# A change to a kernel

A Trainium2 kernel in raw Bass. Each change is traced through the code before it is run; then its result is given, and at the end why.

## The inputs

From the reference program:

~~~python
kernel_name = 'mk_adj_ffn_d2_adj_r2_713ed9'
~~~

The reference program's inputs, by name, type and shape:

~~~text
x: float32 [2048, 128]
adj: int32 [2048, 2048]
L0_gnn_W_gcn: float32 [127, 127]
L0_gnn_W_att: float32 [128, 128]
L0_gnn_a_att: float32 [256, 1]
L0_ffn_weight: float32 [128, 128]
L0_ffn_bias: float32 [128]
L1_gnn_W: float32 [128, 128]
L1_gnn_a: float32 [256, 1]
L1_ffn_Wq_pk: float32 [128, 1024]
L1_ffn_pk_keys: float32 [2, 128, 8, 64]
L1_ffn_Wq: float32 [128, 1024]
L1_ffn_keys_table: float32 [131072, 128]
L1_ffn_values_table: float32 [131072, 128]
L1_ffn_Wo: float32 [1024, 128]
~~~

## The kernel

This version passes the check below. Parts that the changes do not touch are left out, as marked.

~~~python
from contextlib import ExitStack
import concourse.bass as bass
from concourse import mybir
F32 = mybir.dt.float32
BF16 = mybir.dt.bfloat16
I32 = mybir.dt.int32
U32 = mybir.dt.uint32
ALU = mybir.AluOpType
ACT = mybir.ActivationFunctionType
X = mybir.AxisListType.X
P = 128
N = 2048
T = N // P
D = 128
G = 4
GT = T // G
GC = N // G
HEADS = 8
NKEY = 128
TOPK = 16
DK = D // 2
NKV = NKEY * NKEY
QSCALE = float(D) ** -0.5
LN_EPS = 1e-5
# ... lines 25 to 28 left out
MIN_NORM = 1e-15
LNS_EPS = 1e-8
ALPHA = 0.2
# ... lines 32 to 41 stand in the diff
    def __init__(self):
        self.n = 0
    def one(self):
        self.n += 1
        return 1
def build(nc, x_d, adj_d, wg_d, watt_d, aatt_d, wffn_d, bffn_d, wgat_d, agat_d, wpkq_d, pkk_d, table_d, wo_d, out_d):
    with ExitStack() as ctx:
        def sb(name, shape, dt=F32):
            return ctx.enter_context(nc.sbuf_tensor(name, shape, dt))
        def sem(name):
            return ctx.enter_context(nc.semaphore(name))
        ps = ctx.enter_context(nc.psum_tensor("ps", [P, 8, 512], F32))
        xs = sb("xs", [P, T, D])
        aT = sb("aT", [P, N])
        work = sb("work", [P, 5 * N])
        ring = sb("ring", [P, RING, TOPK, 2 * D])
# ... lines 58 to 64 left out
        hB = work[:, 3 * N:4 * N].rearrange("p (t d) -> p t d", t=T)
        s2b = work[:, 4 * N:5 * N]
        xnf, uf, hBf, xsf = work[:, 0:N], work[:, N:2 * N], work[:, 3 * N:4 * N], xs[:, :, :].rearrange("p t d -> p (t d)")
        maskb = ring[:, :, :, :].rearrange("p r k c -> p (r k c)").bitcast(BF16).rearrange("p (t n) -> p t n", t=T)
        ptg = work[:, 0:N].rearrange("p (s n) -> p s n", s=4)
# ... lines 70 to 76 left out
        ident = sb("ident", [P, P])
# ... lines 78 to 89 left out
        stats = sb("stats", [P, T, 6])
        mv = sb("mv", [P, T, 2])
# ... lines 92 to 98 left out
        rinv = sb("rinv", [P, T])
        wpkq = sb("wpkq", [P, 2 * D])
        keyd = sb("keyd", [P, 2 * NKEY])
        wo = sb("wo", [P, D])
        qpk = sb("qpk", [P, P])
        qT = sb("qT", [P, 8, P])
        sim = sb("sim", [P, 2, 2 * NKEY])
# ... lines 106 to 110 left out
        best = sb("best", [P, 2, TOPK])
# ... lines 112 to 115 left out
        rows = sb("rows", [P, RING, TOPK], U32)
        nbest = sb("nbest", [P, 2])
        wexp = sb("wexp", [P, 2, TOPK])
        wsum = sb("wsum", [P, 2])
        wrec = sb("wrec", [P, 2])
# ... lines 121 to 126 stand in the diff
        nmax = sb("nmax", [P, 2])
        psum_row = sb("psum_row", [P, 4])
        prec = sb("prec", [P, 4])
        oT = sb("oT", [P, P])
        in_x, in_w, in_wg, in_adj = sem("in_x"), sem("in_w"), sem("in_wg"), [sem(f"in_adj{i}") for i in range(3)]
        const_pool = sem("const_pool")
        wg_zero, const_ok, sign_ok = sem("wg_zero"), sem("const_ok"), sem("sign_ok")
        staged_free, dve_done, act_done = sem("staged_free"), sem("dve_done"), sem("act_done")
        to_act, from_act = sem("to_act"), sem("from_act")
        rows_ready, tr_full, tr_sb = sem("rows_ready"), sem("tr_full"), sem("tr_sb")
        mm_full, mm_read, prep_sb = sem("mm_full"), sem("mm_read"), sem("prep_sb")
        abs_ready, sgn_ready, sgn_full, sgn_sb = sem("abs_ready"), sem("sgn_ready"), sem("sgn_full"), sem("sgn_sb")
        t_ready, v_ready, lr_ready = sem("t_ready"), sem("v_ready"), sem("lr_ready")
        p_ready, p_used, pt_full, pt_sb = sem("p_ready"), sem("p_used"), sem("pt_full"), sem("pt_sb")
        hp_full, hp_free = sem("hp_full"), sem("hp_free")
# ... lines 142 to 147 stand in the diff
        gathered = [[sem(f"gathered{i}_{q}") for q in range(QUARTERS)] for i in range(RING)]
        slot_free = sem("slot_free")
        kv_full, kt_full, kt_sb = sem("kv_full"), sem("kt_full"), sem("kt_sb")
        s_full, nmax_full, prob_full = sem("s_full"), sem("nmax_full"), sem("prob_full")
        ot_full, ot_sb, proj_full, bank1_free = sem("ot_full"), sem("ot_sb"), sem("proj_full"), sem("bank1_free")
        out_ready, out_done = sem("out_ready"), sem("out_done")
        block = ctx.enter_context(nc.Block())
        @block.sync
        def _(sp):
            sp.dma_start(xs[:, :, :], x_d.rearrange("(t p) d -> p t d", p=P)).then_inc(in_x, 16)
# ... lines 158 to 161 left out
            def load_head(h):
                sp.dma_start(wpkq[:, :], wpkq_d[h]).then_inc(head_in, 16)
                sp.dma_start(keyd[0:DK, 0:NKEY], pkk_d[h, 0:DK, :]).then_inc(head_in, 16)
                sp.dma_start(keyd[DK:2 * DK, NKEY:2 * NKEY], pkk_d[h, DK:2 * DK, :]).then_inc(head_in, 16)
# ... lines 166 to 211 left out
        def _(dve):
# ... lines 213 to 217 left out
            def ask():
                dve.wait_ge(from_act, 1)
                dve.sem_inc(from_act, -1)
            def layernorm(to_turn=True):
                dve.wait_ge(dve_done, c.n)
                for t in range(T):
                    v.bn_stats(stats[:, t, :], xs[:, t, :]).then_inc(dve_done, c.one())
                dve.wait_ge(dve_done, c.n)
                for t in range(T):
                    v.bn_aggr(mv[:, t, :], stats[:, t, :]).then_inc(dve_done, c.one())
                dve.wait_ge(dve_done, c.n)
                v.tensor_scalar(S[0], mv[:, :, 1], LN_EPS, None, ALU.add).then_inc(to_act, 1)
                ask()
                v.reciprocal(S[2], S[1]).then_inc(dve_done, c.one())
                dve.wait_ge(dve_done, c.n)
                v.tensor_tensor(S[1], S[0], S[2], ALU.mult).then_inc(dve_done, c.one())
                dve.wait_ge(dve_done, c.n)
                v.tensor_tensor(S[1], S[1], S[2], ALU.mult).then_inc(dve_done, c.one())
                dve.wait_ge(dve_done, c.n)
                v.tensor_scalar(S[1], S[1], -0.5, 1.5, ALU.mult, ALU.add).then_inc(dve_done, c.one())
                dve.wait_ge(dve_done, c.n)
                v.tensor_tensor(S[2], S[2], S[1], ALU.mult).then_inc(dve_done, c.one())
                dve.wait_ge(dve_done, c.n)
                for t in range(T):
                    ins = v.tensor_scalar(xn[:, t, :], xs[:, t, :], mv[:, t, 0:1], S[2][:, t:t + 1],
                                         ALU.subtract, ALU.mult)
                    if to_turn and t % GT == GT - 1:
                        ins.then_inc(rows_ready, 1)
                    else:
                        ins.then_inc(dve_done, c.one())
                dve.wait_ge(dve_done, c.n)
# ... lines 249 to 328 left out
            def masked(layer, t):
                if layer == 0:
                    dve.wait_ge(in_adj[t % 3], 16 * (t // 3 + 1))
                    v.tensor_scalar(maskb[:, t, :], staged[:, t % 3, :], 0.0, MASK_FILL, ALU.is_le, ALU.mult).then_inc(dve_done, c.one())
                    dve.wait_ge(dve_done, c.n)
                    dve.sem_inc(staged_free, 1)
                slots = ROW_SLOTS[layer]
                if t >= slots:
                    dve.wait_ge(p_used, 1)
                    dve.sem_inc(p_used, -1)
                v.tensor_tensor_reduce(prow_of(layer, t), s2b[:, :], maskb[:, t, :], 1.0, LOWEST,
                                            ALU.add, ALU.max, mrow[:, t:t + 1]).then_inc(dve_done, c.one())
                if layer == 1 and t > 0:
                    leaky(t - 1)
                dve.wait_ge(dve_done, c.n)
                col = slice(t, t + 1)
                if layer == 0:
                    v.tensor_tensor(mq[:, col], mrow[:, col], s1[:, col], ALU.add).then_inc(dve_done, c.one())
                    dve.wait_ge(dve_done, c.n)
                    v.tensor_tensor(nb[:, col], s1[:, col], mq[:, col], ALU.subtract).then_inc(t_ready, 1)
                else:
                    dve.sem_inc(t_ready, 1)
                    v.tensor_tensor(mq[:, col], mrow[:, col], s1[:, col], ALU.add).then_inc(dve_done, c.one())
                    dve.wait_ge(dve_done, c.n)
# ... lines 353 to 384 stand in the diff
                    v.tensor_scalar(xnf[:, cols], uf[:, cols], 0.0, None, ALU.min).then_inc(to_act, 1)
                for g in range(G):
                    cols = slice(g * GC, (g + 1) * GC)
                    ask()
                    v.scalar_tensor_tensor(hBf[:, cols], xnf[:, cols], -1.0, uf[:, cols], ALU.add, ALU.max).then_inc(dve_done, c.one())
                dve.wait_ge(dve_done, c.n)
            dve.wait_ge(in_w, 16 * 7)
            dve.wait_ge(const_ok, 1)
            for layer in range(2):
                v.tensor_scalar(a2b[:, layer, :], ones[:, :], avec[:, layer, 1:2], None, ALU.mult).then_inc(dve_done, c.one())
            v.scalar_tensor_tensor(wabs[:, :], wffn[:, :], -1.0, wffn[:, :], ALU.mult, ALU.max).then_inc(dve_done, c.one())
            dve.wait_ge(dve_done, c.n)
            v.tensor_scalar(wabs[:, :], wabs[:, :], LNS_EPS, None, ALU.add).then_inc(dve_done, c.one())
# ... lines 398 to 404 stand in the diff
            ask()
            v.tensor_scalar(S[7], S[6], ARC_MIN, None, ALU.max).then_inc(dve_done, c.one())
            v.tensor_scalar(S[10], S[5], MIN_NORM, None, ALU.max).then_inc(dve_done, c.one())
            dve.wait_ge(dve_done, c.n)
            v.tensor_scalar(S[8], S[7], 1.0, None, ALU.subtract).then_inc(dve_done, c.one())
            v.reciprocal(S[11], S[10]).then_inc(dve_done, c.one())
            dve.wait_ge(dve_done, c.n)
            v.scalar_tensor_tensor(S[9], S[7], 1.0, S[8], ALU.add, ALU.mult).then_inc(to_act, 1)
            ask()
            v.tensor_tensor(S[13], S[7], S[12], ALU.add).then_inc(to_act, 1)
            ask()
            v.tensor_tensor(S[15], S[14], S[11], ALU.mult).then_inc(dve_done, c.one())
            dve.wait_ge(dve_done, c.n)
            v.tensor_tensor(xn[:, :, 1:D], hB[:, :, 1:D], bc(S[15], D - 1), ALU.mult).then_inc(to_act, 1)
            ask()
            v.tensor_scalar(hB[:, :, 1:D], xn[:, :, 1:D], 0.5, 0.5, ALU.mult, ALU.add).then_inc(dve_done, c.one())
            dve.wait_ge(dve_done, c.n)
            v.tensor_tensor(u[:, :, 1:D], hB[:, :, 1:D], hB[:, :, 1:D], ALU.mult).then_inc(dve_done, c.one())
            dve.wait_ge(dve_done, c.n)
            v.tensor_reduce(S[3], u[:, :, 1:D], X, ALU.add).then_inc(to_act, 1)
            ask()
            v.tensor_scalar(S[5], S[4], MIN_NORM, None, ALU.max).then_inc(to_act, 1)
            ask()
            v.reciprocal(S[8], S[5]).then_inc(dve_done, c.one())
            v.tensor_tensor(S[9], S[6], S[7], ALU.subtract).then_inc(dve_done, c.one())
# ... lines 430 to 433 left out
            v.tensor_tensor(u[:, :, 1:D], hB[:, :, 1:D], bc(S[10], D - 1), ALU.mult).then_inc(dve_done, c.one())
# ... lines 435 to 437 left out
            v.tensor_scalar(S[14], S[12], 1.0, None, ALU.add).then_inc(to_act, 1)
            v.tensor_tensor(xs[:, :, 1:D], xs[:, :, 1:D], u[:, :, 1:D], ALU.add).then_inc(dve_done, c.one())
            ask()
            v.tensor_tensor(xs[:, :, 0], xs[:, :, 0], S[15], ALU.add).then_inc(dve_done, c.one())
            layernorm()
            for g in range(G):
                dve.wait_ge(xT_sb, 1)
                dve.sem_inc(xT_sb, -1)
                cols = slice(g * GC, (g + 1) * GC)
                v.scalar_tensor_tensor(hT[:, cols], aT[:, cols], -1.0, aT[:, cols], ALU.mult, ALU.max).then_inc(dve_done, c.one())
                dve.wait_ge(dve_done, c.n)
                v.tensor_scalar(hT[:, cols], hT[:, cols], LNS_EPS, None, ALU.add).then_inc(abs_ready, 1)
            for g in range(G):
                dve.wait_ge(sgn_sb, 1)
                dve.sem_inc(sgn_sb, -1)
                cols = slice(g * GC, (g + 1) * GC)
                v.tensor_tensor(xnf[:, cols], ps[:, g, :], uf[:, cols], ALU.mult).then_inc(dve_done, c.one())
                dve.wait_ge(dve_done, c.n)
                v.tensor_tensor(xn[:, g * GT:(g + 1) * GT, :], xn[:, g * GT:(g + 1) * GT, :],
                                     bffn[:, :].unsqueeze(1).to_broadcast([P, GT, D]), ALU.add).then_inc(dve_done, c.one())
                dve.wait_ge(dve_done, c.n)
# ... lines 459 to 468 stand in the diff
                s = t % 2
                dve.wait_ge(sim_sb, 1)
                dve.sem_inc(sim_sb, -1)
                dve.sem_inc(sim_free, 1)
                v.max(half[:, 0, 0, 0:8], sim[:, s, 0:NKEY])
                v.max(half[:, 1, 0, 0:8], sim[:, s, NKEY:2 * NKEY]).then_inc(dve_done, c.one())
            def find_replace(t):
                s = t % 2
                for p in range(2):
                    one = sim[:, s, p * NKEY:(p + 1) * NKEY]
                    v.match_replace(simr[:, p, :], half[:, p, 0, 0:8], one, LOWEST)
                    v.max_index(pos[:, p, 0:8], half[:, p, 0, 0:8], one)
            def find_second(t):
                for p in range(2):
                    v.max(half[:, p, 0, 8:16], simr[:, p, :])
            def find_index(t):
                for p in range(2):
                    v.max_index(pos[:, p, 8:16], half[:, p, 0, 8:16], simr[:, p, :])
            def find_rows(t):
                v.tensor_copy(half[:, 0, 1, :], pos[:, 0, :])
                v.tensor_scalar(half[:, 1, 1, :], pos[:, 1, :], float(NKEY), hoff[:, 0:1], ALU.mult, ALU.add)
            def find_pairs(t):
# ... lines 491 to 497 left out
            def find_best(t):
                v.tensor_copy(cand_ps, cand[:, 1, :])
                v.max(best[:, t % 2, 0:8], cand[:, 0, :])
            def find_best_replace(t):
# ... lines 502 to 504 left out
            def find_best_second(t):
# ... lines 506 to 521 left out
            def weigh_1(t):
                dve.wait_ge(wexp_ready, 1)
                dve.sem_inc(wexp_ready, -1)
                v.reciprocal(wrec[:, t % 2:t % 2 + 1], wsum[:, t % 2:t % 2 + 1])
            def weigh_2(t):
                v.tensor_scalar(wgt[:, t % 4, :], wexp[:, t % 2, :], wrec[:, t % 2:t % 2 + 1], None, ALU.mult)
            def sum_rows(t, k):
                row, w = ring[:, t % RING, k, :], wgt[:, t % 4, k:k + 1]
# ... lines 530 to 532 left out
                return v.scalar_tensor_tensor(a, row, w, a, ALU.mult, ALU.add)
# ... lines 534 to 543 left out
            def add_out_2(t):
                if t == T - 1:
                    dve.sem_inc(wo_used, 1)
                v.scalar_tensor_tensor(xs[:, t, :], ps[:, 1, P:2 * P], prec[:, t % 4:t % 4 + 1], xs[:, t, :],
                                       ALU.mult, ALU.add).then_inc(bank1_free, 1)
            def add_sums(t):
                v.tensor_tensor(kv[:, t, :], acc[:, t % 2, :], acc_ps, ALU.add).then_inc(kv_full, 1)
            def landed(h, t, q):
                dve.wait_ge(gathered[t % RING][q], h * (16 * QK * (T // RING)) + 16 * QK * (t // RING + 1))
# ... lines 553 to 565 stand in the diff
                    f(t)
                    settle()
                look_up_5(t)
            def step(h, t, first, last):
                a = (t + AHEAD) % T
                find = not (last and t >= T - AHEAD)
                prev = not (first and t == 0)
                out = not (first and t < 2)
                weigh = not (last and t >= T - AHEAD + 1)
                if t == T - AHEAD and find:
                    v.tensor_scalar(hoff[:, :], hoff[:, :], float(NKV), None, ALU.add)
# ... lines 577 to 579 left out
                if find:
                    find_replace(a)
                if out:
                    add_out_1((t - 2) % T)
                if t == 1:
                    add_sums(0)
                    v.drain()
                if last and t == T - 1:
# ... lines 588 to 628 left out
                if find:
                    find_best_second(a)
                sum_pair(t, 14)
                settle()
                dve.sem_inc(slot_free, 1)
# ... lines 634 to 637 left out
                if t > 0:
                    add_sums(t)
                    if not find:
                        v.drain()
# ... lines 642 to 647 left out
                    look_up_4(a)
                    settle()
                    look_up_5(a)
# ... lines 651 to 665 stand in the diff
            for t in range(T):
                step(0, t, True, False)
            settle()
# ... lines 669 to 680 left out
            v.drain()
            add_out_2(T - 2)
            add_out_1(T - 1)
            v.drain()
            v.scalar_tensor_tensor(xs[:, T - 1, :], ps[:, 1, P:2 * P], prec[:, 3:4], xs[:, T - 1, :],
                                   ALU.mult, ALU.add).then_inc(out_ready, 1)
        @block.scalar
        def _(act):
# ... lines 689 to 699 left out
            def answer(out, in_, func, scale=1.0):
                act.wait_ge(to_act, 1)
                act.sem_inc(to_act, -1)
                s.activation(out, in_, func, scale=scale).then_inc(from_act, 1)
            def turned(reader):
                for g in range(G):
                    act.wait_ge(tr_full, 1)
                    act.sem_inc(tr_full, -1)
                    s.activation(aT[:, g * GC:(g + 1) * GC], ps[:, g, :], ACT.Copy).then_inc(reader, 1)
# ... lines 709 to 720 left out
            turned(tr_sb)
            act.wait_ge(in_w, 16 * 7)
            s.activation(wsgn[:, :], wffn[:, :], ACT.Sign).then_inc(sign_ok, 1)
            def prepare():
                for g in range(G):
                    act.wait_ge(hT_full, 1)
                    act.sem_inc(hT_full, -1)
                    s.activation(hT[:, g * GC:(g + 1) * GC], ps[:, g, :], ACT.Copy).then_inc(hT_sb, 1)
            def attend(layer):
                def turned_probs(n):
                    act.wait_ge(pt_full, 1)
                    act.sem_inc(pt_full, -1)
                    s.activation(ptg[:, n % 3, :], ps[:, TURN_BANKS[n % 3], :], ACT.Copy).then_inc(pt_sb, 1)
                def add_s1(t):
                    act.wait_ge(t_ready, 1)
                    act.sem_inc(t_ready, -1)
                    row = prow_of(1, t)
                    s.activation(row, row, ACT.Identity, bias=s1[:, t:t + 1]).then_inc(v_ready, 1)
                def probs(t):
                    row = prow_of(layer, t)
                    if layer == 0:
                        act.wait_ge(t_ready, 1)
                        act.sem_inc(t_ready, -1)
                    else:
                        act.wait_ge(lr_ready, 1)
# ... lines 746 to 766 stand in the diff
                answer(xnf[:, g * GC:(g + 1) * GC], xnf[:, g * GC:(g + 1) * GC], ACT.Exp)
            answer(sc[:, 5:7, :], sc[:, 3:5, :], ACT.Sqrt)
            answer(S[12], S[9], ACT.Sqrt)
            answer(S[14], S[13], ACT.Ln)
            answer(xn[:, :, 1:D], xn[:, :, 1:D], ACT.Tanh, scale=0.5)
            answer(S[4], S[3], ACT.Sqrt)
            act.wait_ge(to_act, 1)
            act.sem_inc(to_act, -1)
            s.activation(S[6], S[5], ACT.Exp)
            s.activation(S[7], S[5], ACT.Exp, scale=-1.0).then_inc(from_act, 1)
            answer(S[15], S[14], ACT.Sqrt)
            answer(S[1], S[0], ACT.Sqrt)
            turned(xT_sb)
            for g in range(G):
                act.wait_ge(abs_ready, 1)
                act.sem_inc(abs_ready, -1)
                s.activation(sgT[:, g * GC:(g + 1) * GC], aT[:, g * GC:(g + 1) * GC], ACT.Sign).then_inc(sgn_ready, 1)
            for g in range(G):
                act.wait_ge(sgn_full, 1)
                act.sem_inc(sgn_full, -1)
                s.activation(uf[:, g * GC:(g + 1) * GC], ps[:, 4 + g, :], ACT.Sign).then_inc(sgn_sb, 1)
            answer(S[1], S[0], ACT.Sqrt)
# ... lines 789 to 798 stand in the diff
                s.activation(qpk[:, :], ps[:, 2, 0:P], ACT.Copy)
                s.activation(qT[:, t % 8, :], ps[:, 2, P:2 * P], ACT.Copy, scale=QSCALE).then_inc(qp_sb, 1)
                act.wait_ge(sim_full, 1)
                act.sem_inc(sim_full, -1)
# ... lines 803 to 813 stand in the diff
                L = (t + 1) * P
                s.activation(prob[:, t % 2, 0:L], ps[:, 4:8, :].rearrange("p b n -> p (b n)")[:, 0:L], ACT.Exp,
                             bias=nmax[:, t % 2:t % 2 + 1], accum_out=psum_row[:, t % 4:t % 4 + 1]).then_inc(prob_full, 1)
            def turned_out(t, parity):
                for b in range(t // 4 + 1):
# ... lines 819 to 821 left out
                    s.activation(pts[:, (parity + b) % 2, 0:n * P], ps[:, 2 + (parity + b) % 2, 0:n * P],
                                 ACT.Copy).then_inc(pt_sb, 1)
                act.wait_ge(ot_full, 1)
                act.sem_inc(ot_full, -1)
                s.activation(oT[:, :], ps[:, 1, 0:P], ACT.Copy).then_inc(ot_sb, 1)
            def key_out(t):
                act.wait_ge(kt_full, 1)
# ... lines 829 to 838 stand in the diff
                    softmax(t - 1)
                    key_out(t)
                    turned_out(t - 1, PARITY[t - 1])
                    return
                if not (first and t == 0):
                    softmax((t - 1) % T)
# ... lines 845 to 854 stand in the diff
                for t in range(T):
                    step(t, False, False)
            for t in range(T):
# ... lines 858 to 861 left out
        def _(pe):
            m = nc.tensor
            def turn(rows_sem):
                for g in range(G):
                    pe.wait_ge(rows_sem, 1)
                    pe.sem_inc(rows_sem, -1)
                    for i in range(GT):
                        ins = m.transpose(ps[:, g, i * P:(i + 1) * P], xn[:, g * GT + i, :], ident[:, :])
                    ins.then_inc(tr_full, 1)
            pe.wait_ge(const_ok, 1)
            turn(rows_ready)
            pe.wait_ge(in_wg, 16)
            for g in range(G):
                pe.wait_ge(tr_sb, 1)
                pe.sem_inc(tr_sb, -1)
                for i in range(GT):
                    t = g * GT + i
                    ins = m.matmul(ps[:, 4 + g, i * P:(i + 1) * P], aT[:, t * P:(t + 1) * P], wg[:, :],
                                   start=True, stop=True)
                ins.then_inc(mm_full, 1)
            turn(rows_ready)
            def prepare(w, layer):
                for g in range(G):
                    pe.wait_ge(tr_sb, 1)
                    pe.sem_inc(tr_sb, -1)
                    m.matmul(ps[:, g, :], w[:, :], aT[:, g * GC:(g + 1) * GC], start=True, stop=True).then_inc(hT_full, 1)
                for g in range(G):
                    for i in range(GT):
                        t = g * GT + i
                        ins = m.matmul(ps[:, 4 + g, i * P:(i + 1) * P], aT[:, t * P:(t + 1) * P], w[:, :],
                                       start=True, stop=True)
                    ins.then_inc(h_full, 1)
                pe.wait_ge(h_sb, 1)
                pe.sem_inc(h_sb, -1)
                pe.wait_ge(hT_sb, G)
                pe.sem_inc(hT_sb, -G)
                for t in range(T):
                    ins = m.matmul(ps[:, 4, t:t + 1], hT[:, t * P:(t + 1) * P], avec[:, layer, 0:1], start=True, stop=True)
                ins.then_inc(s_full1, 1)
                for g in range(G):
                    m.matmul(ps[:, g, :], a2b[:, layer, :], hT[:, g * GC:(g + 1) * GC], start=True, stop=True).then_inc(s2_full, 1)
                pe.wait_ge(h_sb, G - 1)
                pe.sem_inc(h_sb, -(G - 1))
                pe.wait_ge(s2_sb, 1)
# ... lines 906 to 911 stand in the diff
                        pe.wait_ge(p_ready, 1)
                        pe.sem_inc(p_ready, -1)
                    row = prow_of(layer, t)
                    for i in range(4):
                        j = 4 * b + i
                        ins = m.transpose(ps[:, TURN_BANKS[n % 3], i * P:(i + 1) * P], row[:, j * P:(j + 1) * P], ident[:, :])
# ... lines 918 to 931 stand in the diff
                    if b == T // 4 - 1:
                        ins.then_inc(hp_full, 1)
                turn_probs(0)
                turn_probs(1)
                for n in range(len(blocks)):
# ... lines 937 to 944 stand in the diff
            prepare(watt, 0)
            attend(0)
            turn(rows_ready)
            pe.wait_ge(sign_ok, 1)
            for g in range(G):
# ... lines 950 to 954 left out
                for i in range(GT):
                    t = g * GT + i
                    ins = m.matmul(ps[:, 4 + g, i * P:(i + 1) * P], sgT[:, t * P:(t + 1) * P], wsgn[:, :],
                                   start=True, stop=True)
                ins.then_inc(sgn_full, 1)
# ... lines 960 to 968 stand in the diff
                    pe.sem_inc(head_in, -48)
                pe.wait_ge(sim_free, 1)
                pe.sem_inc(sim_free, -1)
                cols = aT[:, t * P:(t + 1) * P]
                m.matmul(ps[:, 2, 0:P], wpkq[:, 0:D], cols, start=True, stop=True)
                m.matmul(ps[:, 2, P:2 * P], wpkq[:, D:2 * D], cols, start=True, stop=True).then_inc(qp_full, 1)
                pe.wait_ge(qp_sb, 1)
                pe.sem_inc(qp_sb, -1)
                m.matmul(ps[:, 3, 0:2 * P], qpk[:, :], keyd[:, :], start=True, stop=True).then_inc(sim_full, 1)
            def turn_keys(t):
                pe.wait_ge(kv_full, 1)
                pe.sem_inc(kv_full, -1)
                m.transpose(ps[:, 2, 0:P], kv[:, t, 0:D], ident[:, :]).then_inc(kt_full, 1)
            def scores(t):
                pe.wait_ge(kt_sb, 1)
                pe.sem_inc(kt_sb, -1)
                for at in range(0, t * P, 512):
                    w = min(512, t * P - at)
                    m.matmul(ps[:, 4 + at // 512, 0:w], qT[:, t % 8, :], kT[:, at:at + w], start=True, stop=True)
                own = ps[:, 4 + t // 4, t * P % 512:t * P % 512 + P]
                m.matmul(own, ident[:, :], causal[:, :], start=True, stop=False)
                m.matmul(own, qT[:, t % 8, :], kT[:, t * P:(t + 1) * P], start=False, stop=True).then_inc(s_full, 1)
# ... lines 991 to 993 left out
            def values(t, parity):
                last = t // 4
                def turn_probs(b):
                    for j in range(4 * b, min(4 * b + 4, t + 1)):
                        ins = m.transpose(ps[:, 2 + (parity + b) % 2, j % 4 * P:(j % 4 + 1) * P],
                                          prob[:, t % 2, j * P:(j + 1) * P], ident[:, :])
                    ins.then_inc(pt_full, 1)
# ... lines 1001 to 1003 left out
                for b in range(last + 1):
                    if b < last:
# ... lines 1006 to 1008 left out
                    for j in range(4 * b, min(4 * b + 4, t + 1)):
                        ins = m.matmul(ps[:, 1, 0:P], kv[:, j, D:2 * D], pts[:, (parity + b) % 2, j % 4 * P:(j % 4 + 1) * P],
                                       start=(j == 0), stop=(j == t))
                ins.then_inc(ot_full, 1)
                if t == 0:
                    pe.wait_ge(wo_in, 16)
                    pe.sem_inc(wo_in, -16)
                pe.wait_ge(ot_sb, 1)
# ... lines 1017 to 1024 stand in the diff
                if not (first and t == 0):
                    exponentials()
                if last and t == T - 1:
# ... lines 1028 to 1030 left out
                    return
                if not (first and t == 0):
                    values((t - 1) % T, PARITY[(t - 1) % T])
# ... lines 1034 to 1042 stand in the diff
                for t in range(T):
                    step(t, False, False)
            for t in range(T):
# ... lines 1046 to 1078 left out
~~~

## The check

Each version is built for the chip and then run in the instruction-level simulator with its race detector on. The run must end, and the outputs must be finite and agree with the reference within bounds. A version can fail by a data race, a semaphore race, a deadlock, NaN or inf, wrong values, a read of memory that it has not written, or a refusal by the build. The simulator fills memory that was never written with NaN and refuses most reads of bytes that still belong to an earlier tile.

## Change 1, to the kernel above

~~~diff
--- before.py
+++ after.py
@@ -32,10 +32,17 @@
 RING = 4
 QUARTERS = 4
 QK = TOPK // QUARTERS
-AHEAD = 2
+AHEAD = 4
 ROW_SLOTS = (3, 6)
-OUT_BANKS = (0, 1, 5, 6)
+OUT_BANKS = ((0, 1, 5, 6), (1, 5, 6))
 TURN_BANKS = (2, 3, 4)
+GROUPS = [(0, 1), (1, 4), (4, 8), (8, 12), (12, 16)]
+GROUP_AT = {13: 0, 23: 1, 43: 2, 58: 3}
+QUERY_AT = {15: 0, 25: 1, 37: 2, 50: 3}
+SIM_AT = {17: 0, 27: 1, 39: 2, 52: 3}
+ELU_AT = {7: 0, 17: 1, 34: 2, 50: 3}
+NORM_AT = {10: 0, 20: 1, 37: 2, 55: 3}
+BEST_AT = {32: 0, 46: 1, 60: 2}
 STAIRS = [(0, 1, 16), (1, 1, 8), (2, 2, 5), (4, 4, 3), (8, 8, 1)]
 NCAND = sum(n * w for _, n, w in STAIRS)
 class Count:
@@ -121,6 +128,7 @@
         wgt = sb("wgt", [P, 4, TOPK])
         hoff = sb("hoff", [P, 1])
         acc = sb("acc", [P, 2, 2 * D])
+        fin = sb("fin", [P, 4, D])
         acc_ps = ps[:, 0, 0:2 * D]
         iota_ps = ps[:, 0, 2 * D:2 * D + NCAND]
         cand_ps = ps[:, 0, 3 * D:3 * D + NCAND]
@@ -142,6 +150,7 @@
         h_full, hT_full, hT_sb, h_sb, s_full1, s2_full = sem("h_full"), sem("hT_full"), sem("hT_sb"), sem("h_sb"), sem("s_full1"), sem("s2_full")
         s2_sb, s1_sb = sem("s2_sb"), sem("s1_sb")
         xT_sb = sem("xT_sb")
+        bank7_free, act_ln = sem("bank7_free"), sem("act_ln")
         head_in, head_used, wo_in, wo_used = sem("head_in"), sem("head_used"), sem("wo_in"), sem("wo_used")
         qp_full, qp_sb, sim_full, sim_sb, sim_free = sem("qp_full"), sem("qp_sb"), sem("sim_full"), sem("sim_sb"), sem("sim_free")
         best_ready, wexp_ready, rows_full = sem("best_ready"), sem("wexp_ready"), sem("rows_full")
@@ -353,32 +362,70 @@
                     v.scalar_tensor_tensor(mm[:, col], mq[:, col], ALPHA, mq[:, col], ALU.mult, ALU.max).then_inc(dve_done, c.one())
                     dve.wait_ge(dve_done, c.n)
                     v.tensor_scalar(nb[:, col], mm[:, col], -1.0, None, ALU.mult).then_inc(dve_done, c.one())
+                    if t % RING == RING - 1:
+                        dve.sem_inc(slot_free, 1)
             def leaky(t):
                 dve.wait_ge(v_ready, 1)
                 dve.sem_inc(v_ready, -1)
                 row = prow_of(1, t)
                 v.scalar_tensor_tensor(row, row, ALPHA, row, ALU.mult, ALU.max).then_inc(lr_ready, 1)
-            def collect(t):
+            def collect(layer, t):
                 dve.wait_ge(hp_full, 1)
                 dve.sem_inc(hp_full, -1)
                 v.reciprocal(rinv[:, t:t + 1], rsum[:, t:t + 1]).then_inc(dve_done, c.one())
                 dve.wait_ge(dve_done, c.n)
-                v.tensor_scalar(u[:, t, :], ps[:, OUT_BANKS[t % 4], 0:D], rinv[:, t:t + 1], None, ALU.mult).then_inc(dve_done, c.one())
+                v.tensor_scalar(u[:, t, :], ps[:, OUT_BANKS[layer][t % len(OUT_BANKS[layer])], 0:D], rinv[:, t:t + 1], None, ALU.mult).then_inc(dve_done, c.one())
                 dve.wait_ge(dve_done, c.n)
                 dve.sem_inc(hp_free, 1)
-            def attend(layer):
-                slots = ROW_SLOTS[layer]
-                lag = slots if layer == 0 else slots - 1
+            def rows_done(layer):
+                dve.wait_ge(p_used, ROW_SLOTS[layer])
+                dve.sem_inc(p_used, -ROW_SLOTS[layer])
+            def attend_first():
+                lag = ROW_SLOTS[0]
                 for t in range(T):
-                    masked(layer, t)
+                    masked(0, t)
                     if t >= lag:
-                        collect(t - lag)
-                if layer == 1:
-                    leaky(T - 1)
+                        collect(0, t - lag)
                 for t in range(T - lag, T):
-                    collect(t)
-                dve.wait_ge(p_used, slots)
-                dve.sem_inc(p_used, -slots)
+                    collect(0, t)
+                rows_done(0)
+            def elu_in(g):
+                lo, hi = GROUPS[g]
+                v.tensor_scalar(fin[:, 0:hi - lo, :], u[:, lo:hi, :], 0.0, None, ALU.min).then_inc(to_act, 1)
+            def elu_out(g):
+                lo, hi = GROUPS[g]
+                part = fin[:, 0:hi - lo, :]
+                ask()
+                v.scalar_tensor_tensor(part, part, -1.0, u[:, lo:hi, :], ALU.add, ALU.max).then_inc(dve_done, c.one())
+                dve.wait_ge(dve_done, c.n)
+                v.tensor_tensor(xs[:, lo:hi, :], xs[:, lo:hi, :], part, ALU.add).then_inc(dve_done, c.one())
+                dve.wait_ge(dve_done, c.n)
+                for t in range(lo, hi):
+                    v.bn_stats(stats[:, t, :], xs[:, t, :]).then_inc(dve_done, c.one())
+                dve.wait_ge(dve_done, c.n)
+                for t in range(lo, hi):
+                    v.bn_aggr(mv[:, t, :], stats[:, t, :]).then_inc(dve_done, c.one())
+                dve.wait_ge(dve_done, c.n)
+                v.tensor_scalar(S[0][:, lo:hi], mv[:, lo:hi, 1], LN_EPS, None, ALU.add).then_inc(to_act, 1)
+            def normal(g):
+                lo, hi = GROUPS[g]
+                var, tmp, r = S[0][:, lo:hi], S[1][:, lo:hi], S[2][:, lo:hi]
+                ask()
+                v.tensor_tensor(tmp, var, r, ALU.mult).then_inc(dve_done, c.one())
+                dve.wait_ge(dve_done, c.n)
+                v.tensor_tensor(tmp, tmp, r, ALU.mult).then_inc(dve_done, c.one())
+                dve.wait_ge(dve_done, c.n)
+                v.tensor_scalar(tmp, tmp, -0.5, 1.5, ALU.mult, ALU.add).then_inc(dve_done, c.one())
+                dve.wait_ge(dve_done, c.n)
+                v.tensor_tensor(r, r, tmp, ALU.mult).then_inc(dve_done, c.one())
+                dve.wait_ge(dve_done, c.n)
+                for t in range(lo, hi):
+                    ins = v.tensor_scalar(fin[:, t - lo, :], xs[:, t, :], mv[:, t, 0:1], S[2][:, t:t + 1],
+                                          ALU.subtract, ALU.mult)
+                    if t == hi - 1:
+                        ins.then_inc(rows_ready, 1)
+                    else:
+                        ins.then_inc(dve_done, c.one())
             def elu():
                 for g in range(G):
                     cols = slice(g * GC, (g + 1) * GC)
@@ -398,7 +445,7 @@
             dve.wait_ge(dve_done, c.n)
             dve.sem_inc(prep_sb, 1)
             prepare(0)
-            attend(0)
+            attend_first()
             elu()
             square_sum(S[3], hB, xn)
             v.tensor_scalar(S[4], S[3], 1.0, None, ALU.add).then_inc(to_act, 1)
@@ -459,10 +506,6 @@
                 v.tensor_tensor(xsf[:, cols], xsf[:, cols], xnf[:, cols], ALU.add).then_inc(dve_done, c.one())
             layernorm()
             prepare(1)
-            attend(1)
-            elu()
-            v.tensor_tensor(xsf, xsf, hBf, ALU.add).then_inc(dve_done, c.one())
-            layernorm()
             def settle():
                 dve.wait_ge(dve_done, c.n)
             def find_start(t):
@@ -553,13 +596,16 @@
             def sum_pair(t, k):
                 sum_rows(t, k)
                 sum_rows(t, k + 1).then_inc(dve_done, c.one())
-            def find_all(t):
+            def find_halves(t):
                 find_start(t)
                 if t == 0:
                     v.tensor_copy(iota_ps, iota[:, :])
                 settle()
-                for f in (find_replace, find_second, find_index, find_rows, find_pairs, find_best, find_best_replace,
-                          find_best_second):
+                for f in (find_replace, find_second, find_index):
+                    f(t)
+                    v.drain()
+            def find_all(t):
+                for f in (find_rows, find_pairs, find_best, find_best_replace, find_best_second):
                     f(t)
                     v.drain()
                 for f in (find_best_index, look_up_1, look_up_2, look_up_3, look_up_4):
@@ -651,15 +697,68 @@
                 if last and t == T - 1:
                     settle()
                     dve.sem_inc(out_ready, 1)
-            dve.sem_inc(slot_free, RING)
+            def weigh(t):
+                weigh_1(t)
+                v.drain()
+                weigh_2(t)
             dve.sem_inc(sim_free, 1)
             dve.sem_inc(bank1_free, 1)
-            for t in range(AHEAD):
-                find_all(t)
-                if t < AHEAD - 1:
-                    weigh_1(t)
-                    v.drain()
-                    weigh_2(t)
+            for t in range(6):
+                masked(1, t)
+            collect(1, 0)
+            elu_in(0)
+            masked(1, 6)
+            elu_out(0)
+            collect(1, 1)
+            masked(1, 7)
+            normal(0)
+            collect(1, 2)
+            masked(1, 8)
+            collect(1, 3)
+            elu_in(1)
+            masked(1, 9)
+            elu_out(1)
+            find_halves(0)
+            normal(1)
+            find_all(0)
+            masked(1, 10)
+            collect(1, 4)
+            collect(1, 5)
+            masked(1, 11)
+            collect(1, 6)
+            find_halves(1)
+            find_all(1)
+            masked(1, 12)
+            collect(1, 7)
+            elu_in(2)
+            masked(1, 13)
+            elu_out(2)
+            collect(1, 8)
+            weigh(0)
+            masked(1, 14)
+            normal(2)
+            collect(1, 9)
+            find_halves(2)
+            find_all(2)
+            masked(1, 15)
+            leaky(T - 1)
+            collect(1, 10)
+            collect(1, 11)
+            elu_in(3)
+            collect(1, 12)
+            elu_out(3)
+            weigh(1)
+            find_halves(3)
+            normal(3)
+            find_all(3)
+            collect(1, 13)
+            collect(1, 14)
+            collect(1, 15)
+            rows_done(1)
+            elu_in(4)
+            weigh(2)
+            elu_out(4)
+            normal(4)
             settle()
             dve.sem_inc(dve_done, -c.n)
             c.n = 0
@@ -746,21 +845,71 @@
                         act.sem_inc(lr_ready, -1)
                     s.activation(row, row, ACT.Exp, bias=nb[:, t:t + 1],
                                  accum_out=rsum[:, t:t + 1]).then_inc(p_ready, 1)
+                def beside(n):
+                    if layer == 0:
+                        return
+                    if n in ELU_AT:
+                        elu_exp(ELU_AT[n])
+                    if n in NORM_AT:
+                        norm_root(NORM_AT[n])
+                    if n - 1 in GROUP_AT:
+                        group_out(GROUP_AT[n - 1])
+                    if n - 1 in QUERY_AT:
+                        query_out()
+                    if n - 1 in SIM_AT:
+                        sim_out(SIM_AT[n - 1])
+                    if n in BEST_AT:
+                        exp_best(BEST_AT[n])
                 if layer == 1:
                     add_s1(0)
                     add_s1(1)
                 probs(0)
                 if layer == 1:
                     add_s1(2)
+                    add_s1(3)
                 for t in range(T):
                     turned_probs(4 * t)
+                    beside(4 * t)
                     if t + 1 < T:
                         probs(t + 1)
                     turned_probs(4 * t + 1)
+                    beside(4 * t + 1)
                     turned_probs(4 * t + 2)
-                    if layer == 1 and t + 3 < T:
-                        add_s1(t + 3)
+                    beside(4 * t + 2)
+                    if layer == 1 and t + 4 < T:
+                        add_s1(t + 4)
                     turned_probs(4 * t + 3)
+                    beside(4 * t + 3)
+            def elu_exp(g):
+                lo, hi = GROUPS[g]
+                answer(fin[:, 0:hi - lo, :], fin[:, 0:hi - lo, :], ACT.Exp)
+            def norm_root(g):
+                lo, hi = GROUPS[g]
+                act.wait_ge(to_act, 1)
+                act.sem_inc(to_act, -1)
+                s.activation(S[1][:, lo:hi], S[0][:, lo:hi], ACT.Ln).then_inc(act_ln, 1)
+                act.wait_ge(act_ln, 1)
+                act.sem_inc(act_ln, -1)
+                s.activation(S[2][:, lo:hi], S[1][:, lo:hi], ACT.Exp, scale=-0.5).then_inc(from_act, 1)
+            def group_out(g):
+                lo, hi = GROUPS[g]
+                act.wait_ge(tr_full, 1)
+                act.sem_inc(tr_full, -1)
+                s.activation(aT[:, lo * P:hi * P], ps[:, 7, 0:(hi - lo) * P], ACT.Copy).then_inc(bank7_free, 1)
+            def query_out():
+                act.wait_ge(qp_full, 1)
+                act.sem_inc(qp_full, -1)
+                s.activation(qpk[:, :], ps[:, 7, 0:P], ACT.Copy).then_inc(qp_sb, 1)
+            def sim_out(t):
+                act.wait_ge(sim_full, 1)
+                act.sem_inc(sim_full, -1)
+                s.activation(sim[:, t % 2, :], ps[:, 7, 2 * P:4 * P], ACT.Copy).then_inc(sim_sb, 1)
+                s.activation(qT[:, t % 8, :], ps[:, 7, P:2 * P], ACT.Copy, scale=QSCALE).then_inc(bank7_free, 1)
+            def exp_best(t):
+                act.wait_ge(best_ready, 1)
+                act.sem_inc(best_ready, -1)
+                s.activation(wexp[:, t % 2, :], best[:, t % 2, :], ACT.Exp, bias=nbest[:, t % 2:t % 2 + 1],
+                             accum_out=wsum[:, t % 2:t % 2 + 1]).then_inc(wexp_ready, 1)
             prepare()
             attend(0)
             for g in range(G):
@@ -789,10 +938,11 @@
             turned(tr_sb)
             prepare()
             attend(1)
-            for g in range(G):
-                answer(xnf[:, g * GC:(g + 1) * GC], xnf[:, g * GC:(g + 1) * GC], ACT.Exp)
-            answer(S[1], S[0], ACT.Sqrt)
-            turned(tr_sb)
+            elu_exp(4)
+            norm_root(4)
+            group_out(4)
+            query_out()
+            sim_out(AHEAD)
             def project_out(t):
                 act.wait_ge(qp_full, 1)
                 act.sem_inc(qp_full, -1)
@@ -803,11 +953,6 @@
                 if t == T - 1:
                     act.sem_inc(head_used, 1)
                 s.activation(sim[:, t % 2, :], ps[:, 3, 0:2 * P], ACT.Copy).then_inc(sim_sb, 1)
-            def exp_best(t):
-                act.wait_ge(best_ready, 1)
-                act.sem_inc(best_ready, -1)
-                s.activation(wexp[:, t % 2, :], best[:, t % 2, :], ACT.Exp, bias=nbest[:, t % 2:t % 2 + 1],
-                             accum_out=wsum[:, t % 2:t % 2 + 1]).then_inc(wexp_ready, 1)
             def softmax(t):
                 act.wait_ge(nmax_full, 1)
                 act.sem_inc(nmax_full, -1)
@@ -829,10 +974,10 @@
                 act.sem_inc(kt_full, -1)
                 s.activation(kT[:, t * P:(t + 1) * P], ps[:, 2, 0:P], ACT.Copy).then_inc(kt_sb, 1)
             def step(t, first, last):
-                if not (last and t >= T - 1):
-                    exp_best((t + 1) % T)
-                if not (last and t >= T - 3):
-                    project_out((t + 3) % T)
+                if not (last and t >= T - AHEAD + 1):
+                    exp_best((t + AHEAD - 1) % T)
+                if not (last and t >= T - AHEAD - 1):
+                    project_out((t + AHEAD + 1) % T)
                 if t == 1:
                     key_out(0)
                 if last and t == T - 1:
@@ -845,10 +990,6 @@
                     turned_out((t - 1) % T, PARITY[(t - 1) % T])
                 if t > 0:
                     key_out(t)
-            project_out(0)
-            project_out(1)
-            exp_best(0)
-            project_out(2)
             for t in range(T):
                 step(t, True, False)
             with act.Fori(1, HEADS - 1):
@@ -906,6 +1047,7 @@
                 pe.sem_inc(s2_sb, -1)
             def attend(layer):
                 blocks = [(t, b) for t in range(T) for b in range(T // 4)]
+                banks = len(OUT_BANKS[layer])
                 def turn_probs(n):
                     t, b = blocks[n]
                     if b == 0:
@@ -918,14 +1060,14 @@
                     ins.then_inc(pt_full, 1)
                 def sum_probs(n):
                     t, b = blocks[n]
-                    if b == 0 and t >= 4:
+                    if b == 0 and t >= banks:
                         pe.wait_ge(hp_free, 1)
                         pe.sem_inc(hp_free, -1)
                     pe.wait_ge(pt_sb, 1)
                     pe.sem_inc(pt_sb, -1)
                     for i in range(4):
                         j = 4 * b + i
-                        ins = m.matmul(ps[:, OUT_BANKS[t % 4], 0:D], ptg[:, n % 3, i * P:(i + 1) * P], hB[:, j, :],
+                        ins = m.matmul(ps[:, OUT_BANKS[layer][t % banks], 0:D], ptg[:, n % 3, i * P:(i + 1) * P], hB[:, j, :],
                                        start=(j == 0), stop=(j == T - 1))
                         if b == 1 and i == 0:
                             ins.then_inc(p_used, 1)
@@ -937,8 +1079,40 @@
                     if n + 2 < len(blocks):
                         turn_probs(n + 2)
                     sum_probs(n)
-                pe.wait_ge(hp_free, 4)
-                pe.sem_inc(hp_free, -4)
+                    if layer == 1:
+                        if n in GROUP_AT:
+                            group(GROUP_AT[n])
+                        if n in QUERY_AT:
+                            query(QUERY_AT[n])
+                        if n in SIM_AT:
+                            similar()
+                pe.wait_ge(hp_free, banks)
+                pe.sem_inc(hp_free, -banks)
+            def group(g):
+                lo, hi = GROUPS[g]
+                pe.wait_ge(rows_ready, 1)
+                pe.sem_inc(rows_ready, -1)
+                if g > 0:
+                    pe.wait_ge(bank7_free, 1)
+                    pe.sem_inc(bank7_free, -1)
+                for i in range(hi - lo):
+                    ins = m.transpose(ps[:, 7, i * P:(i + 1) * P], fin[:, i, :], ident[:, :])
+                ins.then_inc(tr_full, 1)
+            def query(t):
+                if t == 0:
+                    pe.wait_ge(head_in, 48)
+                    pe.sem_inc(head_in, -48)
+                pe.wait_ge(bank7_free, 1)
+                pe.sem_inc(bank7_free, -1)
+                pe.wait_ge(sim_free, 1)
+                pe.sem_inc(sim_free, -1)
+                cols = aT[:, t * P:(t + 1) * P]
+                m.matmul(ps[:, 7, 0:P], wpkq[:, 0:D], cols, start=True, stop=True)
+                m.matmul(ps[:, 7, P:2 * P], wpkq[:, D:2 * D], cols, start=True, stop=True).then_inc(qp_full, 1)
+            def similar():
+                pe.wait_ge(qp_sb, 1)
+                pe.sem_inc(qp_sb, -1)
+                m.matmul(ps[:, 7, 2 * P:4 * P], qpk[:, :], keyd[:, :], start=True, stop=True).then_inc(sim_full, 1)
             pe.wait_ge(in_w, 16 * 7)
             pe.wait_ge(prep_sb, 1)
             pe.sem_inc(prep_sb, -1)
@@ -960,9 +1134,11 @@
             turn(rows_ready)
             prepare(wgat, 1)
             attend(1)
-            turn(rows_ready)
-            pe.wait_ge(tr_sb, G)
-            pe.sem_inc(tr_sb, -G)
+            group(4)
+            query(AHEAD)
+            similar()
+            pe.wait_ge(bank7_free, 1)
+            pe.sem_inc(bank7_free, -1)
             def project(t):
                 if t == 0:
                     pe.wait_ge(head_in, 48)
@@ -1017,8 +1193,8 @@
                 pe.sem_inc(ot_sb, -1)
                 m.matmul(ps[:, 1, P:2 * P], oT[:, :], wo[:, :], start=True, stop=True).then_inc(proj_full, 1)
             def step(t, first, last):
-                if not (last and t >= T - 3):
-                    project((t + 3) % T)
+                if not (last and t >= T - AHEAD - 1):
+                    project((t + AHEAD + 1) % T)
                 if t == 1:
                     turn_keys(0)
                     scores(0)
@@ -1034,9 +1210,6 @@
                 if t > 0:
                     turn_keys(t)
                     scores(t)
-            project(0)
-            project(1)
-            project(2)
             for t in range(T):
                 step(t, True, False)
             with pe.Fori(1, HEADS - 1):
~~~

### Trace

1. Hunks in order.
 - Constants: `AHEAD` 2→4, `OUT_BANKS` per layer (layer 1: banks 1, 5, 6), and the schedule dicts.
 - New `fin` [P,4,D], 2 KiB per partition. New semaphores `bank7_free` and `act_ln`.
 - DVE: `masked` gives `slot_free` at t=3,7,11,15. `collect` takes a layer. `attend_first`, `elu_in`, `elu_out` and `normal` are new. The serial attend(1)/elu/layernorm goes, and a hand-made schedule of `masked`, `collect`, `find_*` and `weigh` replaces it.
 - ACT: `beside(n)` with `elu_exp`, `norm_root`, `group_out`, `query_out`, `sim_out`, `exp_best`; `add_s1` runs one tile earlier.
 - PE: `group`, `query`, `similar` on bank 7; `step` looks ahead AHEAD+1.

2. Ring against mask. `maskb` is the ring viewed as BF16: 16 tiles × 4 KiB = 64 KiB, and a ring slot is 16×256×4 = 16 KiB, so slot r holds mask tiles 4r..4r+3. Does a gather overwrite a mask tile still to be read? The increment at t=4r+3 follows `dve.wait_ge(dve_done, c.n)` after the `tensor_tensor_reduce` that reads `maskb[:, t, :]`. Four increments replace the removed `dve.sem_inc(slot_free, RING)`. Closed; the gather code itself is left out.

3. Banks in layer 1. Turns use 2, 3, 4, outputs 1, 5, 6, the side work 7, and the DVE lookup (`iota_ps`, `cand_ps`) bank 0. Bank 0 left `OUT_BANKS[1]`, so the `iota_ps` copy meets no PE write there.

4. Bank 7 handshake. PE order by n: group0 13, query0 15, sim0 17, group1 23, query1 25, sim1 27, query2 37, sim2 39, group2 43, query3 50, sim3 52, group3 58, then group4, query4, sim4. Each group after 0 and each query waits one `bank7_free`; each `group_out` and the last activation of `sim_out` gives one. Five of each give ten, consumed 4+5+1 by the final PE wait: balanced. `similar` writes columns 256–511 only after `qp_sb`, when ACT's read of columns 0–127 has ended. No collision there.

5. Data for queries: query0 needs aT tile 0 (group 0); query1–3 need tiles 1–3 (group 1, n=23); query4 needs tile 4 (group 2). The `bank7_free` taken before each, or an earlier one on PE, covers the `group_out` write.

6. Reuse of `fin`: `elu_in(g)` has no explicit wait on the transpose of group g-1. elu_in(1) follows collect(3), whose `hp_full` comes from PE n=15, after group0 at 13. elu_in(2) follows collect(7), n=31>23; elu_in(3) follows collect(11), n=47>43; elu_in(4) follows collect(15), n=63>58. TensorE matmuls complete in program order, as the Trainium skill's TensorE page states, so those waits cover the transposes.

7. Does the interleaving deadlock? First trips: `masked(0..5)` needs add_s1(0..4). ACT gives 0–3 before the loop, and add_s1(4) at n=2 needs only masked(4). Probs(1) needs leaky(1), inside masked(2). Collect(0) needs sum n=3. ACT stops at n=7 for elu_in(0), which only needs that collect. masked(6) needs add_s1(5), at n=6, before the stop. elu_out(0) then feeds norm_root(0) at n=10; add_s1(6) follows and lets masked(7) go; normal(0) gives `rows_ready` before PE 13.

8. Next: masked(8) needs add_s1(7) at n=14, behind group_out(0). That needs PE 13, and PE 12 needs collect(0): done. Collect(3) needs n=15; elu_exp(1) at 17 follows. masked(9) needs add_s1(8) at n=18, behind sim_out(0), from PE 17: available. find_halves(0) then has `sim_sb`. normal(1) needs norm_root(1) at 20; PE sum 20 needs collect(2): done. Group1 at 23 follows.

9. Middle: query1 at 25 needs `sim_free` from find_start(0): done. Add_s1(10) at n=26 needs masked(10), which needs add_s1(9) at 22 and p_used(4), n=17. Sum 28 needs collect(4), reached before masked(11). find_halves(1) needs sim_out(1) at ACT 28. Exp_best(0) at 32 has find_all(0). elu_exp(2) at 34 has elu_in(2), which follows collect(7), n=31. masked(13) needs add_s1(12), just after that exp. norm_root(2) at 37 has elu_out(2). masked(14) needs add_s1(13) at 38, behind query_out(2), from PE 37; `sim_free` came from find_start(1). normal(2) precedes group2 at 43.

10. Last: masked(15) needs add_s1(14) at 42; leaky(15) needs add_s1(15) at 46, after exp_best(1), ready. Sum 48 needs collect(9): done. Collect(12) needs n=51, past query3 at 50, whose `sim_free` is find_start(2): done. elu_exp(3) at 50 has elu_in(3), placed before collect(12). norm_root(3) at 55 has elu_out(3); normal(3) needs it and precedes group3 at 58. Sum 56 needs collect(11), sum 60 collect(12). Collect(15) needs 63. `p_used`: 16 given, 10 in `masked`, 6 in `rows_done(1)`. `hp_free`: 13 waits plus 3. No cycle appears.

11. The `to_act`/`from_act` pairs never overlap: each elu_in, elu_out, normal follows in order, matching ACT's order 7,10,17,20,34,37,50,55 and the tail. In `norm_root`, Ln then Exp on S[1] are separated by `act_ln`, which covers the same-engine read. Numerically exp(-0.5·ln var) gives 1/sqrt, then one Newton step on DVE: consistent.

12. Lookup buffers. `best` and `wexp` have two slots: find_all(2) comes after weigh(0), find_all(3) after weigh(1), and step 0's find(4) after weigh(2). `exp_best(3)` is taken by step 0 as (0+4-1). `wgt` slot (t+3)%4 differs from t%4. `qT` slot (t+5)%8 last served scores(t-3), ahead on PE. Project(5) in step 0 waits `sim_free` from find_start(4), given in DVE's step 0.

13. AHEAD equals RING: does `rows[a % 4]` overwrite offsets of a running gather? `look_up_4(a)` is printed after `sum_pair(t, 14)`, where the slot's rows have all been used, and after `slot_free`. Which look_up writes `rows` is left out. Loop limits T-AHEAD-1=11 (projecting 16) and T-AHEAD=12 agree among the engines.

14. Does `prow_of(1, t)` share memory with `aT`? Its lines are left out, so this stays unsettled; nothing printed shows an overlap. `fin` avoids `xn`, which `ptg` covers. SBUF growth is 2 KiB, total not formable.

15. Weighing: no fault follows from the printed lines. The riskiest new access is the unguarded rewrite of `fin`, closed by `dve.wait_ge(hp_full, 1)` in the preceding `collect`. Unseen aliasing of the layer 1 rows is the main remaining doubt. The forecast is a pass.

Verdict before the run: it passes the check (chance of passing: 73 in 100).

### Result

The version passed the check.

## Why change 1 passed

A near version deadlocked:

~~~text
DeadlockException: Deadlock detected!
simulate(): machine quiescent with 5 timeline(s) still parked — deadlock:
  Core 0: DVE waits for ACT, ACT waits for DVE.
  The program has branches, so an instruction said to be still to come may never run.
  Core 0: DVE is stuck at I-1793 (EventSemaphore, just before kernel.py:371): v_ready (Sem126) is 0 and must be >= 1. ACT I-6582 (Activation, kernel.py:837) would add 1, but comes 7 instructions after I-6575, where ACT is stuck; 10 more instructions would add to it.
[cut]
~~~

From that version to this one:

~~~diff
--- before.py
+++ after.py
@@ -867,4 +867,5 @@
                 if layer == 1:
                     add_s1(2)
+                    add_s1(3)
                 for t in range(T):
                     turned_probs(4 * t)
@@ -876,6 +877,6 @@
                     turned_probs(4 * t + 2)
                     beside(4 * t + 2)
-                    if layer == 1 and t + 3 < T:
-                        add_s1(t + 3)
+                    if layer == 1 and t + 4 < T:
+                        add_s1(t + 4)
                     turned_probs(4 * t + 3)
                     beside(4 * t + 3)
~~~

The schedule could break most easily where DVE and ACT wait on each other in layer 1. DVE's program order is `elu_in(0)`, `masked(1, 6)`, `elu_out(0)`. `masked(1, 6)` calls `leaky(5)`, which needs the `v_ready` from `add_s1(5)`. Only then does `elu_out(0)` give the `to_act` that `norm_root(0)` waits for at n=10.

In this version `add_s1(t + 4)` with t=1 puts `add_s1(5)` at n=6, ahead of both ACT stops, `elu_exp(0)` at 7 and `norm_root(0)` at 10.

In the near version `add_s1(t + 3)` puts it at n=10, and there `beside(4 * t + 2)` runs first. ACT then waits in `norm_root(0)` for `to_act`, while DVE waits in `leaky(5)` for `v_ready`: a cycle. The message fits: `v_ready` is 0, and ACT is stuck a few instructions before the Activation that would add 1. It does not name the tile, but "10 more instructions would add to it" leaves `add_s1(6)` to `add_s1(15)`, so the missing one is `add_s1(5)`. That ACT's wait is the one in `norm_root(0)` is likely, from the code.

The rule comes from the code: each engine's stream runs in order, so a `v_ready` that DVE needs must stand before ACT's wait for what DVE gives afterwards.

The trace in hindsight. Step 7 decided it: "masked(6) needs add_s1(5), at n=6, before the stop", followed by `norm_root(0)` at n=10. Steps 8 to 10 carry the same check to the last tile. Step 15 named the rewrite of `fin` as the riskiest access, while the near version broke on the `add_s1` lead that step 7 had closed. Step 13 leaves open which lookup writes `rows`, and step 14 leaves open where `prow_of(1, t)` lies; both rest on left-out lines. The pass shows no fault there in the simulator and settles nothing about the chip. Step 2 leaves the gather code unseen.

To carry over. When work with its own handshake is interleaved into two engines' in-order streams, check for each new wait that every earlier step the other engine needs before its increment already stands ahead of that wait, including the order within one loop slot.
